# A change to a kernel

A Trainium2 kernel in raw Bass for eight cores. Each change is traced through the code before it is run; then its result is given, and at the end why.

## The inputs

From the reference program:

~~~python
kernel_name = 'mk_sandwich_d1_jaxref_1024_06d1b7'
~~~

The reference program's inputs, by name, type and shape, before any split over the cores:

~~~text
L0_attn_x: float32 [8, 2048, 1024]
L0_attn_in_proj_w: float32 [4096, 1024]
L0_attn_conv_w: float32 [2048, 1, 4]
L0_attn_conv_b: float32 [2048]
L0_attn_x_proj_w: float32 [33, 2048]
L0_attn_dt_proj_w: float32 [2048, 1]
L0_attn_dt_proj_b: float32 [2048]
L0_attn_A_log: float32 [2048, 16]
L0_attn_D: float32 [2048]
L0_attn_out_proj_w: float32 [1024, 2048]
L0_ffn_Wq: float32 [16, 1024, 64]
L0_ffn_Wk: float32 [16, 1024, 64]
L0_ffn_Wv: float32 [16, 8, 1024, 64]
L0_ffn_Wo: float32 [16, 8, 64, 1024]
L0_ffn_Wsel_v: float32 [16, 8, 1024]
L0_ffn_Wsel_o: float32 [16, 8, 1024]
L0_ffn_ln1_g: float32 [1024]
L0_ffn_ln1_b: float32 [1024]
L0_ffn_ln2_g: float32 [1024]
L0_ffn_ln2_b: float32 [1024]
L0_ffn_W1: float32 [1024, 4096]
L0_ffn_b1: float32 [4096]
L0_ffn_W2: float32 [4096, 1024]
L0_ffn_b2: float32 [1024]
~~~

## The kernel

This version passes the check below. Parts that the changes do not touch are left out, as marked.

~~~python
import numpy as np
import ml_dtypes
from contextlib import ExitStack
import concourse.bass as bass
import concourse.mybir as mybir
from concourse.bass_utils import run_bass_kernel_spmd
F32 = mybir.dt.float32
BF16 = mybir.dt.bfloat16
FP16 = mybir.dt.float16
AF = mybir.ActivationFunctionType
OP = mybir.AluOpType
AX = mybir.AxisListType
bf16 = ml_dtypes.bfloat16
S, D, DIN, NN = 2048, 1024, 2048, 16
ST, DC, KD = 16, 16, 8
TC, TW = 4, 512
HH, PP, EE, FF = 16, 64, 8, 4096
EPS = 1e-5
def _host_prep(inp):
# ... lines 20 to 29 left out
    for nm, key in [("convb", "L0_attn_conv_b"), ("dskip", "L0_attn_D"),
                    ("dtw", "L0_attn_dt_proj_w"), ("dtb", "L0_attn_dt_proj_b")]:
# ... lines 32 to 36 left out
    xp = np.asarray(inp["L0_attn_x_proj_w"], f)
# ... lines 38 to 75 left out
    for nm, key in [("lng1", "L0_ffn_ln1_g"), ("lnb1", "L0_ffn_ln1_b"),
                    ("lng2", "L0_ffn_ln2_g"), ("lnb2", "L0_ffn_ln2_b")]:
# ... lines 78 to 87 left out
def _build():
# ... lines 89 to 108 left out
    d_cosr = din("cosr", [128, S])
    d_sinr = din("sinr", [128, S])
# ... lines 111 to 116 left out
    d_w1b = nc.dram_tensor("w1b", [32, 128, 1024], BF16, kind="Internal").ap()
    d_w2b = nc.dram_tensor("w2b", [32, 128, 1024], BF16, kind="Internal").ap()
# ... lines 119 to 127 left out
    sbt = lambda name, shape, dt: es.enter_context(nc.sbuf_tensor(name, list(shape), dt))
# ... lines 129 to 132 left out
    c_id = sbt("c_id", [128, 128], BF16)
    c_id16 = sbt("c_id16", [128, 128], FP16)
    c_bT = sbt("c_bT", [128, 256], BF16)
    c_eps = sbt("c_eps", [128, 1], F32)
    xc_a = sbt("xc_a", [128, DC * S], BF16)
# ... lines 138 to 146 left out
    def mksem_after(new, old):
        semn[new], cnt[new] = semn[old], 0
        semb[new] = semb.get(old, 0) + cnt[old]
    mksem("qc", "ca", "qcx", *[f"ax{i}" for i in range(8)], *[f"bw{i}" for i in range(6)],
# ... lines 151 to 153 left out
    def inc(inst, name, k=1):
        inst.then_inc(semn[name], k)
        cnt[name] += k
        return cnt[name]
    def wge(eng, name, val):
        if val > 0:
            eng.wait_ge(semn[name], val + semb.get(name, 0))
    DMA_SEMS = set()
    def dma(eng, qname, out, in_):
        DMA_SEMS.add(qname)
        eng.dma_start(out=out, in_=in_).then_inc(semn[qname], 16)
        cnt[qname] += 16
        return cnt[qname]
# ... lines 167 to 172 left out
    sbd = lambda name, shape, dt: esSD.enter_context(nc.sbuf_tensor(name, list(shape), dt))
# ... lines 174 to 180 left out
    mid = sbd("mid", [128, 28 * TW], BF16)
# ... lines 182 to 187 left out
    diagB = [dgall[:, i * NN * 128:(i + 1) * NN * 128] for i in range(8)]
# ... lines 189 to 205 left out
    mksem("dtr0", "dtr1", "dd0", "dd1", "bx", "hp", "ysp", "uu", "ut", "ute", "sk", "dg", "hz",
          "ssr0", "ssr1", "xr0", "xr1", "ln", "lns", *CBS, "wo3",
          "wu", "tt", "te", "qe", "wr0", "wr1")
    NDI = TC * DC
    NG = NDI * NN
    NTOK = TC * 4
    chunk = lambda di: slice((di // DC) * TW, (di // DC + 1) * TW)
    xch = lambda di: xc_tile(di % DC)[:, chunk(di)]
    HT = S // 2
    wxt = ([dgall[:, (8 + j) * 1024:(9 + j) * 1024] for j in range(8)]
           + [w[:] for w in woD] + [srcbD[:]]
           + [xrD[:, 512 * j:512 * j + 512].bitcast(BF16) for j in range(2)] + [mid[:, 12320:13344]])
    WXS = [0, 1, 2, 2, 3, 3, 3, 3, 4, 4, 4, 4, 5, 5, 5, 5]
    xg = lambda i: (cb_sb if (i // 4) % 2 == 0 else dgall)[
        :, (i % 4) * 2048:(i % 4 + 1) * 2048].bitcast(F32)
    xng = [mid[:, 2 * TW * i:2 * TW * (i + 1)] for i in range(2)]
# ... lines 222 to 228 stand in the diff
    dpf = [sbd(f"dpf{j}", [128, DC], F32) for j in range(3)]
    dres = [sbd(f"dres{j}", [128, DC], F32) for j in range(2)]
    bnF = [sbd(f"bnF{i}", [128, 12], F32) for i in range(2)]
# ... lines 232 to 238 stand in the diff
    def bt_pe(t, h):
        wge(t, "xc", h + 1)
        wge(t, "ev", 16)
        for st in range(8):
            last = t.transpose(psTF[h][:, st * 16:(st + 1) * 16],
                               xp_sb[h][0:16, st * 128:(st + 1) * 128],
                               c_id[0:16, 0:16])
        inc(last, "bt")
    def xc_act(s, h):
        wge(s, "xp", h + 1)
        wge(s, "xc", inc(s.copy(xp_sb[h][0:65, :], psO[0:65, :]), "xc"))
# ... lines 250 to 257 stand in the diff
    for i in range(NTD):
        base = (i // 4 + 1) * DC * NN + 40 * (i % 4) + 16
        for k in range(16):
            ops.setdefault(base + 2 * k, []).append(("op", i, k))
        for nm, at in [("lnA", 33), ("xrm", 34), ("lnC", 36), ("lnD", 37), ("src", 39)]:
            ops.setdefault(base + at, []).append((nm, i, 0))
        gt = base + 43 + (7 - (base + 43)) % NN
        ops.setdefault(gt, []).append(("T", i, gt // NN))
        ops.setdefault(gt + 2, []).append(("Te", i, 0))
    for c in range(TC - 1):
        for m in range(16):
            g = (c + 1) * DC * NN + 188 + 4 * m
            ops.setdefault(g, []).append(("qk", c * 16 + m, 0))
            ops.setdefault(g + 1, []).append(("qk", c * 16 + m, 1))
            ops.setdefault(g + 3, []).append(("qke", c * 16 + m, 0))
    for g, nm in [(2, "xc"), (5, "bt"), (6, "be")]:
# ... lines 274 to 325 left out
    def rstd_act(s, b):
# ... lines 327 to 329 left out
        wge(s, "sf", inc(s.activation(nmD[b][:], nmD[b][:], AF.Identity,
                                      scale=rD[b][:, 0:1]), "sf"))
# ... lines 332 to 344 left out
    def op_act(s, nm, i):
# ... lines 346 to 354 left out
        elif nm == "src":
# ... lines 356 to 360 left out
            inc(s.activation(srcbD[:], xrD[:], AF.Identity, scale=rD[1][:, 0:1],
                             bias=nmD[1][:, 0:1]), "lns")
# ... lines 363 to 373 left out
    def dt_act(s, di):
# ... lines 375 to 378 left out
        wge(s, "sf", inc(s.activation(dt[:], dtr_b[(di // DC) % 2][:], AF.Exp,
                                      scale=c_dtw[:, di % DC:di % DC + 1],
                                      bias=c_dtb[:, di % DC:di % DC + 1]), "sf"))
# ... lines 382 to 404 left out
        for sb in range(4):
# ... lines 406 to 439 left out
    def diag_gp(gp, tc, sb, n2):
# ... lines 441 to 443 left out
        idb = bass.AP(c_id[:].tensor, c_id[:].offset, [c_id[:].ap[0], [0, 2], [1, 128]])
        bcol = bass.AP(c_bT[:].tensor, c_bT[:].offset + blk * 16 + n2 * 2,
                       [c_bT[:].ap[0], [1, 2], [0, 128]])
        inc(gp.tensor_tensor(o, idb, bcol, op=OP.mult), "dg")
    QS_CONST = 48
    HAL = []
    order = ([("bn", i) for i in range(6)] + [("rs", 0)] + [("xn", i) for i in range(4)]
             + [x for i in range(4) for x in (("T", i), ("Ev", i))]
             + [("bn", i) for i in range(6, 8)] + [("rs", 1)] + [("xn", i) for i in range(4, 8)]
             + [("bm", 0, 0)] + [x for i in range(4, 8) for x in (("T", i), ("Ev", i))]
             + [("bm", 0, 1)])
    extra = {3: [("bn", 8)], 4: [("bn", 9)], 5: [("bn", 10)], 6: [("bn", 11)],
             7: [("rs", 2)] + [("xn", i) for i in range(8, 12)] + [("bn", 12)],
             8: [("bn", 13)], 9: [("bn", 14), ("T", 8), ("T", 9), ("Ev", 8), ("Ev", 9)],
             10: [("bn", 15), ("T", 10), ("T", 11), ("Ev", 10), ("Ev", 11)],
# ... lines 459 to 465 stand in the diff
            order += [("bm", u, 0), ("bm", u, 1)]
# ... lines 467 to 475 stand in the diff
        for nm, *a in order:
            if nm == "T":
                i = a[0]
# ... lines 479 to 481 left out
                for k in range(8):
                    last = t.transpose(psTF[i % 2][:, k * 128:(k + 1) * 128],
                                       xng[i % 2][:, k * 128:(k + 1) * 128], c_id[:])
# ... lines 485 to 522 left out
    def _(s):
        wge(s, "qc", QS_CONST)
        wge(s, "sf", inc(s.activation(c_A, c_A, AF.Exp), "sf"))
        inc(s.activation(c_A, c_A, AF.Copy, scale=-1.0), "ca")
        for nm, *a in order:
            if nm == "rs":
# ... lines 529 to 532 left out
                wge(s, "sf", inc(s.activation(lvF[:, gs], var, AF.Ln, bias=c_eps[:]), "sf"))
                inc(s.activation(rF[:, gs], lvF[:, gs], AF.Exp, scale=-0.5), "rs")
            elif nm == "Ev":
                i = a[0]
                wge(s, "tn", i + 1)
                dst = bass.AP(act_a[:].tensor, act_a[:].offset + i * 128,
                              [act_a[:].ap[0], [S, 8], [1, 128]])
                inc(s.copy(dst, psTF[i % 2].rearrange("p (j c) -> p j c", j=8)), "ev")
            elif nm == "xs":
                u = a[0]
# ... lines 543 to 550 stand in the diff
                s.copy(x[:, 3:3 + HT], ps)
                if h == 0:
                    inc(s.copy(halF[:, 3 * m:3 * m + 3], ps[:, HT - 3:HT]), "sf")
                else:
                    wge(s, "sf", HAL[m])
                    s.copy(x[:, 0:3], halF[:, 3 * m:3 * m + 3])
                if h == 0:
                    HAL.append(cnt["sf"])
                inc(s.activation(caF[u % 2], ps, AF.Identity, scale=c_convw[:, 4 * m + 3:4 * m + 4],
                                 bias=c_convb[:, m:m + 1]), "t0")
            elif nm == "si":
# ... lines 562 to 567 stand in the diff
            elif nm == "be":
                be_act(s, 0)
            elif nm == "dt0":
# ... lines 571 to 573 left out
            elif nm == "ute0":
                ut_act(s, 0)
    @block.vector
    def _(v):
        wge(v, "qc", QS_CONST)
        v.memset(c_eps[:], EPS)
        src = c_dskip
        for j in range(3):
            wge(v, "vf", inc(v.tensor_copy(dpart[:], src), "vf"))
            wge(v, "vf", inc(v.tensor_copy(dpf[j][:], dpart[:]), "vf"))
            if j < 2:
                wge(v, "vf", inc(v.tensor_tensor(dres[j][:], src, dpf[j][:], op=OP.subtract),
                                 "vf"))
                src = dres[j][:]
        for dc in range(DC):
            for j in range(3):
                o = dc * 384 + j * 128
                last = v.tensor_scalar(ddA[:, o:o + 128], c_id[:], dpf[j][:, dc:dc + 1], None,
                                       op0=OP.mult)
        inc(last, "ddv")
        for nm, *a in order:
            if nm == "xn" and a[0] < 8:
# ... lines 596 to 598 left out
                    wge(v, "tn", i - 1)
                inc(v.tensor_scalar(xng[i % 2], xg(i), mvF[:, 2 * i:2 * i + 1], rF[:, i:i + 1],
                                    op0=OP.subtract, op1=OP.mult), "xn")
# ... lines 602 to 612 stand in the diff
                wge(v, f"ax{i % 8}", 16 * (i // 8 + 1))
                if i >= 2:
                    wge(v, "bn", i - 1)
                bn = bnF[i % 2]
                v.bn_stats(bn[:, 0:6], xg(i)[:, 0:512])
                wge(v, "vf", inc(v.bn_stats(bn[:, 6:12], xg(i)[:, 512:1024]), "vf"))
                inc(v.bn_aggr(mvF[:, 2 * i:2 * i + 2], bn[:]), "bn")
            elif nm == "cv":
# ... lines 621 to 627 stand in the diff
                for kk in range(3):
                    last = v.scalar_tensor_tensor(caF[u % 2], xsF[u % 2][:, kk:kk + HT],
                                                  c_convw[:, 4 * m + kk:4 * m + kk + 1],
                                                  caF[u % 2], op0=OP.mult, op1=OP.add)
                    if kk < 2:
                        wge(v, "vf", inc(last, "vf"))
                inc(last, "cv")
    @block.gpsimd
    def _(gp):
        for m in range(16):
            if m in (0, 2, 4):
                wge(gp, f"ax{(2, 5, 7)[m // 2]}", 16)
            dma(gp, f"bw{WXS[m]}", wxt[m], d_winpx[m])
            if m == 1:
                dma(gp, "qcx", xprojT_sb, d_xprojT)
        for nm, *a in order:
# ... lines 644 to 659 left out
        for dst, src in [(c_pk, d_cpk), (c_id, ident_bf), (c_id16, ident_16)]:
# ... lines 661 to 693 left out
    def _(s):
        for g in range(NG):
# ... lines 696 to 715 left out
            inc(s.activation(daD[g % NDA][:], dtD[di % 2][:], AF.Exp,
                             scale=c_A[:, dc * NN + n: dc * NN + n + 1]), "da")
# ... lines 718 to 785 left out
    def _(sync):
# ... lines 787 to 854 left out
        for tc in range(TC):
# ... lines 856 to 862 left out
        for _, _, fn, args in sorted(ev, key=lambda e: (e[0], e[1])):
            fn(*args)
    esSD.close()
# ... lines 866 to 873 stand in the diff
    big_a = sbt("big_a", [128, 16 * 1024], BF16)
    esGV = ExitStack()
    sbgv = lambda name, shape: esGV.enter_context(nc.sbuf_tensor(name, list(shape), BF16))
    gv_tm = sbgv("gv_tm", [128, S])
    gvo_f = sbgv("gvo_f", [128, S])
    c_sel = sbgv("c_sel", [128, 16 * 128])
    def wslots(u0, u1):
        if u0 < 16:
            ap = big_a[:, u0 * 1024:u1 * 1024]
        elif u0 < 32:
            ap = act_a[:, (u0 - 16) * 1024:(u1 - 16) * 1024]
        else:
            ap = xc_a[:, (u0 - 32) * 1024:(u1 - 32) * 1024]
        return ap.rearrange("p (u c) -> p u c", u=u1 - u0)
    wslot = lambda u: wslots(u, u + 1).squeeze(1)
    cosR = big_a[:, 0:4096].bitcast(F32)
    sinR = big_a[:, 4096:8192].bitcast(F32)
    rsc = [big_a[:, 8192 + j * 1024:9216 + j * 1024].bitcast(F32) for j in range(3)]
    nrm = big_a[0:16, 11264:15360].bitcast(F32)
# ... lines 893 to 904 left out
    patd = nc.inline_tensor(patnp, name="patN").ap()
    NSQ = 4
    esQ = ExitStack()
    sbq = lambda name, shape, dt: esQ.enter_context(nc.sbuf_tensor(name, list(shape), dt))
    psq = lambda name, shape, dt: esQ.enter_context(nc.psum_tensor(name, list(shape), dt))
# ... lines 910 to 920 left out
    c_pat = sbq("c_pat", [128, 6 * 16], BF16)
# ... lines 922 to 929 left out
    mhQ = wr[0:16, 12 * 1024:14 * 1024]
    psO2 = [psq(f"psO2_{i}", [128, 1024], F32) for i in range(2)]
    psSl = [psq(f"psSl{i}", [128, 512], F32) for i in range(2)]
# ... lines 933 to 949 stand in the diff
        wge(eng, "scv", NG)
        wge(eng, "hp", NG // 2)
        wge(eng, "ysp", NG // 2)
        wge(eng, "gy", NDI)
        wge(eng, "qe", QKE3)
        wge(eng, "te", 12)
        wge(eng, "ln", 36)
# ... lines 957 to 1004 stand in the diff
                    last = t.matmul(psSl[b % 2][:, j * 256:(j + 1) * 256],
                                    srcT(k)[:, st * 128:(st + 1) * 128],
# ... lines 1007 to 1009 left out
        elif nm == "op":
            i = a[0]
            if i >= 14:
                wge(t, "ln", 3 * (i - 2) + 2)
            for k in range(16):
                if i == 12 and k % 4 == 0:
                    wge(t, f"wr{k // 4}", 16)
                for hf in range(2):
                    last = t.matmul(psO2[i % 2][:, hf * 512:(hf + 1) * 512],
                                    xc_tile(k)[:, i * 128:(i + 1) * 128],
                                    wr[:, k * 1024 + hf * 512:k * 1024 + (hf + 1) * 512],
                                    start=(k == 0), stop=(k == 15))
# ... lines 1022 to 1029 stand in the diff
                if j == 0 and c >= 1:
                    wge(t, "ne" if part == 0 else "km", c)
                inc(t.matmul(psN[part][0:16, :], c_pat[:, PATOF[m] * 16:(PATOF[m] + 1) * 16],
                             sqQ[x % NSQ][:], start=(j == 0), stop=(j == 7)), "pt")
# ... lines 1034 to 1040 stand in the diff
                                   srQ[i % 2][:, k * 128:(k + 1) * 128], c_id[:])
            inc(last, "tt")
        elif nm == "qk":
            j = a[0]
            m = QKO[j]
            if j == 0:
                wge(t, "te", 16)
            wge(t, f"wq{m // 4}", 16)
            if j >= 4:
                wge(t, "qe", QKE3 + j - 3)
            for k in range(8):
                last = t.matmul(qkbank(j), wr[:, m * 1024 + k * 128:m * 1024 + (k + 1) * 128],
                                srcT(k)[:, cch(3)], start=(k == 0), stop=(k == 7))
            inc(last, "qk3")
    @block.tensor
    def _(t):
        d_done(t)
        for tok in order:
            q_pe(t, *tok)
    def rstdQ(s, b):
        wge(s, "sf", inc(s.activation(lvQ[b][:], mvQ[b][:, 1:2], AF.Ln, bias=c_eps[:]), "sf"))
        s.activation(rQ[b][:], lvQ[b][:], AF.Exp, scale=-0.5)
        wge(s, "sf", inc(s.activation(nmQ[b][:], mvQ[b][:, 0:1], AF.Copy, scale=-1.0), "sf"))
        wge(s, "sf", inc(s.activation(nmQ[b][:], nmQ[b][:], AF.Identity,
                                      scale=rQ[b][:, 0:1]), "sf"))
# ... lines 1066 to 1083 stand in the diff
            if b >= 2:
                wge(s, "tk", b - 1)
            s.copy(lgQ[b % 2][:], psSl[b % 2][:])
            inc(s.activation(sgQ[b % 2][:], psSl[b % 2][:], AF.Sigmoid), "sle")
        elif nm == "xrm":
            i = a[0]
            wge(s, "ln", 3 * i + 1)
            rstdQ(s, 0)
            wge(s, f"xr{i % 2}", 16 * (i // 2 + 1))
            inc(s.activation(xrQ[i % 2][:], xrQ[i % 2][:], AF.Identity,
                             bias=nmQ[0][:, 0:1]), "lns")
        elif nm == "src":
            i = a[0]
            wge(s, "ln", 3 * i + 3)
# ... lines 1098 to 1101 left out
            inc(s.activation(srQ[i % 2][:], xrQ[i % 2][:], AF.Identity, scale=rQ[1][:, 0:1],
                             bias=nmQ[1][:, 0:1]), "lns")
        elif nm == "Te":
            i = a[0]
            wge(s, "tt", i + 1)
            dst = bass.AP(act_a[:].tensor, act_a[:].offset + i * 128,
                          [act_a[:].ap[0], [S, 8], [1, 128]])
            inc(s.copy(dst, psT(i).bitcast(BF16).rearrange(
                "p (j c) -> p j c", j=8)), "te")
        elif nm == "qe":
            j = a[0]
            wge(s, "qk3", j + 1)
            inc(s.copy(role(QKO[j])[:, cch(3)], qkbank(j)), "qe")
# ... lines 1115 to 1120 stand in the diff
            inc(s.activation(mhQ, nrm, AF.Exp, scale=0.5, bias=nmk[0:16, :]), "mhr")
    @block.scalar
    def _(s):
# ... lines 1124 to 1144 stand in the diff
        inc(v.bn_aggr(mvQ[b][:], bnQ[:]), "ln")
    def q_dve(v, nm, *a):
        if nm == "rope":
            rope(v, *a)
        elif nm == "lnA":
            i = a[0]
            wge(v, "qo", i - 11)
            if i >= 13:
                wge(v, "ln", 3 * i)
            statsQ(v, psO2[i % 2], 0)
        elif nm == "lnC":
            i = a[0]
            wge(v, "lns", 2 * i + 1)
            inc(v.scalar_tensor_tensor(xrQ[i % 2][:], psO2[i % 2][:], rQ[0][:, 0:1],
                                       xrQ[i % 2][:], op0=OP.mult, op1=OP.add), "ln")
        elif nm == "lnD":
# ... lines 1161 to 1174 left out
            wge(v, "vf", inc(v.tensor_reduce(gm1[:], g8(lg[:]), axis=AX.X, op=OP.max), "vf"))
            wge(v, "vf", inc(v.tensor_tensor(g8(gsc[:]), g8(lg[:]), mb(gm1), op=OP.is_ge), "vf"))
            wge(v, "vf", inc(v.scalar_tensor_tensor(gsc[:], gsc[:], -1e30, lg[:],
                                                    op0=OP.mult, op1=OP.add), "vf"))
            wge(v, "vf", inc(v.tensor_reduce(gm2[:], g8(gsc[:]), axis=AX.X, op=OP.max), "vf"))
            wge(v, "vf", inc(v.tensor_tensor(g8(gsc[:]), g8(lg[:]), mb(gm2), op=OP.is_ge), "vf"))
# ... lines 1181 to 1191 left out
        elif nm == "km":
            c = a[0]
            wge(v, "pt", 16 * (c + 1))
            inc(v.tensor_reduce(kmx[0:16, c:c + 1], psN[1][0:16, :], axis=AX.X, op=OP.max), "km")
            if c == 3:
                wge(v, "km", 4)
                inc(v.tensor_reduce(nmk[0:16, :], kmx[0:16, :], axis=AX.X, op=OP.max), "km")
    @block.vector
    def _(v):
        d_done(v)
        for tok in order:
            q_dve(v, *tok)
    @block.gpsimd
    def _(gp):
        d_done(gp)
# ... lines 1207 to 1221 stand in the diff
                wge(sync, "lns", 2 * i - 2)
            dma(sync, f"xr{i % 2}", xrQ[i % 2][:], d_x[i * 128:(i + 1) * 128, :])
        def stores(i):
            wge(sync, "ln", 3 * i + 2)
            dma(sync, f"sx{i % 2}", d_x1sp[i * 128:(i + 1) * 128, :], xrQ[i % 2][:])
            wge(sync, "lns", 2 * i + 2)
# ... lines 1228 to 1233 stand in the diff
        xrq_ld(15)
        wge(sync, "qo", 4)
        for g in range(4):
# ... lines 1237 to 1241 left out
        dma(sync, "mh", d_mhat, mhQ)
    esQ.close()
    for new, old in zip([f"wl{j}" for j in range(16)],
                        [*CBS, *WOS, "dd0", "dd1", "dtr0", "dtr1"]):
        mksem_after(new, old)
# ... lines 1247 to 1265 left out
    mksem("vm", "sc", "ex", "av", "vp", "vv", "rl", "on", "one", "hq0", "hq1")
    NP, TP = 8, 256
    WLS = [f"wl{j}" for j in range(16)]
    mksem("gg", "om", "oa", "e1", "e2", "e3", "e5", "okp0", "okp1", "okp2", "okp3",
          "ok0", "ok1", "sr0", "sr1", "as0", "as1", "lnc")
    gix = lambda P, h, j: (P * HH + h) * 2 + j + 1
# ... lines 1272 to 1287 left out
    def om_dve(v, P, h):
        b = P // 2
        for j in range(2):
# ... lines 1291 to 1294 left out
            src = bass.AP(os_[:].tensor, os_[:].offset + h * 512 + (P % 2) * TP,
# ... lines 1296 to 1300 left out
    def ostk_ld(sync, b, h0, h1, sem):
        for hf in range(2):
            dma(sync, sem,
# ... lines 1304 to 1307 left out
    def _(gp):
        for nm in ("sx0", "sx1", "ssr0", "ssr1"):
# ... lines 1310 to 1315 left out
        for h in range(HH):
            if h >= 2:
                wge(gp, "vp", 16 * (h - 1))
            if h == 1:
                wge(gp, "sl", 8)
            dma(gp, f"fw{h % 2}", wvG[h % 2].rearrange("p (k c) -> p k c", k=8),
                d_wv[h].rearrange("k p c -> p k c"))
            for _ in range(3 if h >= 1 else 0):
                if casts:
                    dma(gp, *casts.pop(0))
    PCW, PCF = cnt["pcw"], cnt["pcf"]
    WV0 = cnt["fw0"] - 16 * 8
# ... lines 1328 to 1334 stand in the diff
            sem = f"hq{h % 2}"
# ... lines 1336 to 1342 stand in the diff
            src_k = [(role(4 + h // 8), (h % 8) * 16, 0, 16),
                     (role(6 + h // 8), (h % 8) * 16, 16, 16),
                     (role(12 + h // 4), (h % 4) * 32, 32, 32)]
            for dst, srcs in [(qT_aug[h % 2], src_q), (kT_aug[h % 2], src_k)]:
                for (srt, r0, d0, nr) in srcs:
                    dma(sync, sem, dst[d0:d0 + nr, :],
                        bass.AP(srt.tensor, srt.offset + r0 * srt.ap[0][0],
                                [[srt.ap[0][0], nr], [1, S]]))
            dma(sync, sem, qT_aug[h % 2][64:65, :], d_mhat[h:h + 1, :])
# ... lines 1352 to 1359 left out
        qk_ld(1)
        wge(sync, "gte", 8)
        dma(sync, "csel", c_sel[:], selpat)
# ... lines 1363 to 1369 stand in the diff
                o_spill(NQC * h - 1)
                if h + 1 < HH:
                    qk_ld(h + 1)
            if h == HH - 1:
                wge(sync, "vp", 16 * HH)
# ... lines 1375 to 1380 left out
            for qc in range(NQC - 1):
                o_spill(NQC * h + qc)
                if h == HH - 1 and qc == 0:
# ... lines 1384 to 1396 left out
    def _(t):
        wge(t, "qe", 64)
        def v_half(h, y):
            st, half = y // 2, y % 2
# ... lines 1401 to 1453 left out
        for x in range(NU + 2):
            if x == NU - 3:
                wge(t, "vm", 16 * HH)
                wge(t, "csel", 16)
                gates(t, 0, 0)
            if x < NU:
                scores(x)
                if x // UPH + 1 < HH:
# ... lines 1462 to 1465 left out
    def _(s):
        def recip(c):
            wge(s, "av", 8 * (c + 1))
            if c >= 2:
# ... lines 1470 to 1475 stand in the diff
                       psSl[b % 2][:, 0:128].bitcast(BF16)), "gte")
        for x in range(NU):
            wge(s, "sc", x + 1)
            if x >= NATT:
                wge(s, "av", x - NATT + 1)
            inc(s.activation(attT[x % NATT][:], psS[x % 2][:], AF.Exp, scale=0.125), "ex")
            if x % 8 == 3 and x >= 8:
                recip(x // 8 - 1)
# ... lines 1484 to 1492 stand in the diff
            gvap = bass.AP(gv_tm[:].tensor, gv_tm[:].offset + st * 128 + h * 8,
                           [gv_tm[:].ap[0], [0, 64], [1, 8]])
            vg = vgt[g % 2][:].rearrange("p (a e) -> p a e", e=8)
            inc(v.tensor_tensor(vg, psV[st % 2][:].rearrange("p (a e) -> p a e", e=8),
                                gvap, op=OP.mult), "vm")
            if st == 0 and h >= 2:
                wge(v, "av", UPH * (h - 1))
            wge(v, "vm", g + 1)
            with nc.allow_low_precision(reason="8-term expert sum, fp32 internal"):
                inc(v.tensor_reduce(v_aug[h % 2][:, st * 128:st * 128 + 64], vg,
                                    axis=AX.X, op=OP.add), "vv")
# ... lines 1504 to 1509 left out
        for st in range(16):
# ... lines 1511 to 1524 left out
    sbo = lambda name, shape, dt: esO.enter_context(nc.sbuf_tensor(name, list(shape), dt))
# ... lines 1526 to 1528 left out
    xO = [sbo(f"xO{i}", [128, D], F32) for i in range(2)]
# ... lines 1530 to 1536 left out
    mvO = sbo("mvO", [128, 2], F32)
    lvO = sbo("lvO", [128, 1], F32)
    rO = sbo("rO", [128, 1], F32)
    nmO = sbo("nmO", [128, 1], F32)
    psAcc = pso("psAcc", [128, 3 * 1024], F32)
    for new, old in zip(["ttH", "teH", "h1", "hr2", "h2", "f1", "f2", "f3", "f4", "f5", "f6", "fo",
# ... lines 1543 to 1545 left out
        mksem_after(new, old)
# ... lines 1547 to 1568 left out
    def evac_tr(s, i):
        wge(s, "ttH", i + 1)
        if i >= 4 and i % 4 == 0:
            wge(s, "h1", 32 * (i // 4))
        dst = alnT.rearrange("p (k c) -> p k c", k=8)[:, :, (i % 4) * 128:(i % 4 + 1) * 128]
        inc(s.copy(dst, psTr.rearrange("p (k c) -> p k c", k=8)), "teH")
# ... lines 1575 to 1623 left out
            inc(v.tensor_tensor(xO[b][:], xO[b][:], g1b[:], op=OP.mult), "vf")
# ... lines 1625 to 1630 left out
    def _(v):
# ... lines 1632 to 1634 left out
        for P in range(NP):
            for h in range(HH):
# ... lines 1637 to 1643 left out
                if P >= 1:
                    for tl, part in pieces.get(h, []):
                        epiO_v(v, 2 * (P - 1) + tl, part)
        for part in [1, 2, 4, 5]:
            epiO_v(v, 14, part)
        for part in [1, 2, 4, 5]:
            epiO_v(v, 15, part)
    def rstd(s, lv, mv, r, nm):
        wge(s, "sf", inc(s.activation(lv, mv[:, 1:2], AF.Ln, bias=c_eps[:]), "sf"))
# ... lines 1653 to 1671 stand in the diff
            if i >= 2:
                wge(sync, "e1", i - 1)
            dma(sync, f"sr{i % 2}", srcrl[i % 2][:], d_srcsp[i * 128:(i + 1) * 128, :])
# ... lines 1675 to 1677 left out
        def w_ld(j):
            wge(sync, "oa", oix(NP - 1, j, 1))
            src = d_w1b if j < 8 else d_w2b
            if j == 0:
                wge(sync, "pcf", PCF)
            dma(sync, WLS[j], wslots(4 * j, 4 * j + 4),
                src[(j % 8) * 4:(j % 8) * 4 + 4].rearrange("u p c -> p u c"))
        wge(sync, "on", NQC * HH)
# ... lines 1686 to 1775 left out
    def epiH_s(s, i, part):
        xb = xw[i % 2]
        if part == 0:
            wge(s, "f2", i + 1)
            rstd(s, lvH[:], mvH, rH[:], nmH[:])
            inc(s.activation(xb[:], xb[:], AF.Identity, scale=rH[:, 0:1],
                             bias=nmH[:, 0:1]), "f3")
            wge(s, "f3", i + 1)
        else:
            wge(s, "f4", i + 1)
            rstd(s, lvH[:], mvH, rH[:], nmH[:])
            inc(s.activation(xb[:], xb[:], AF.Identity, scale=rH[:, 0:1],
                             bias=nmH[:, 0:1]), "f5")
            wge(s, "f5", i + 1)
    @block.scalar
    def _(s):
        wge(s, "om", cnt["om"])
        for b in range(4):
            for m in range(32):
                gm = b * 32 + m
                wge(s, "h1", gm + 1)
                if b >= 1 and m == 0:
# ... lines 1798 to 1803 stand in the diff
                    epiH_s(s, 4 * b - 1, 1)
            for tl in range(4):
                if tl >= 1:
                    epiH_s(s, 4 * b + tl - 1, 0)
                if b < 3:
                    evac_tr(s, 4 * (b + 1) + tl)
# ... lines 1810 to 1831 left out
            wge(v, "vf", inc(v.tensor_tensor(xb[:], xb[:], g2b[:], op=OP.mult), "vf"))
            wge(v, "vf", inc(v.tensor_tensor(xb[:], xb[:], b2gb[:], op=OP.add), "vf"))
# ... lines 1834 to 1871 left out
        for nm in [n for n in cnt if n in DMA_SEMS]:
# ... lines 1873 to 1887 left out
~~~

## The check

Each version is built for the chip and then run in the instruction-level simulator with its race detector on. The run must end, and the outputs must be finite and agree with the reference within bounds. A version can fail by a data race, a semaphore race, a deadlock, NaN or inf, wrong values, a read of memory that it has not written, or a refusal by the build. The simulator fills memory that was never written with NaN and refuses most reads of bytes that still belong to an earlier tile.

## Change 1, to the kernel above

~~~diff
--- before.py
+++ after.py
@@ -222,7 +222,7 @@
     xsF = [midf(2048 + 2056 * i, 1028) for i in range(2)]
     caF = [midf(6160 + 2048 * i, 1024) for i in range(2)]
     xprojT_sb = mid[:, 10256:10256 + 16 * 65]
-    ddA = mid[:, 2048:2048 + DC * 384]
+    ddA = xc_a[:, 13 * S:16 * S]
     xp_sb = [mid[:, 11296:12320], sbd("xp_sb1", [128, HT], BF16)[:]]
     halF = sbd("halF", [128, 3 * DC], F32)
     dpart = sbd("dpart", [128, DC], BF16)
@@ -232,7 +232,6 @@
     mvF = sbd("mvF", [128, 2 * 16], F32)
     lvF = sbd("lvF", [128, 16], F32)
     rF = sbd("rF", [128, 16], F32)
-    bTF = sbd("bTF", [128, 64], F32)
     psTF = [psY[i][:].bitcast(BF16) for i in range(2)]
     psXA = [psXZ[:, 1024 * i:1024 * (i + 1)] for i in range(2)]
     hcols = lambda h: slice(h * HT, (h + 1) * HT)
@@ -250,8 +249,6 @@
         dma(s, "xps", d_xpd[:, hcols(h)], xp_sb[h][0:65, :])
     def be_act(s, h):
         wge(s, "bt", h + 1)
-        if h == 0:
-            s.copy(bTF[:], psTF[h][:, 0:64])
         inc(s.copy(c_bT[:, h * 128:(h + 1) * 128], psTF[h][:, 0:128]), "be")
     NTD = NTOK - 4
     ops = {}
@@ -459,7 +456,7 @@
              11: [("rs", 3)] + [("xn", i) for i in range(12, 16)] + [("wzc",)],
              13: [("T", 12), ("T", 13), ("Ev", 12), ("Ev", 13)],
              14: [("T", 14), ("T", 15), ("Ev", 14), ("Ev", 15)],
-             18: [("xc", 0)], 19: [("bt", 0)], 20: [("be", 0)], 21: [("dg0",)],
+             19: [("xc", 0)], 20: [("bt", 0)], 21: [("be", 0)], 22: [("dg0",)],
              27: [("dt0",), ("u0",)]}
     for u in range(32):
         if u > 0:
@@ -467,9 +464,10 @@
         order += [("xs", u)] + extra.get(u, []) + [("cv", u)]
         if u >= 1:
             order += [("si", u - 1)]
-        if u >= 2:
-            order += [("xp", u - 2)]
-    order += [("xp", 30), ("ut0",), ("si", 31), ("xp", 31), ("ute0",)]
+        lag = 3 if u < 20 else 4
+        if u >= lag and u != 20:
+            order += [("xp", u - lag)]
+    order += [("xp", 28), ("xp", 29), ("xp", 30), ("ut0",), ("si", 31), ("xp", 31), ("ute0",)]
     @block.tensor
     def _(t):
         wge(t, "qc", QS_CONST)
@@ -543,8 +541,6 @@
                 h, m = u // 16, u % 16
                 x, ps = xsF[u % 2], psXA[u % 2]
                 wge(s, "bm", u + 1)
-                if u == 0:
-                    wge(s, "ddw", 16)
                 if u >= 2:
                     wge(s, "cv", u - 1)
                     wge(s, "si", u - 1)
@@ -562,6 +558,8 @@
                 u = a[0]
                 h, m = u // 16, u % 16
                 wge(s, "cv", u + 1)
+                if u == 13:
+                    wge(s, "ddw", 16)
                 inc(s.activation(xc_tile(m)[:, hcols(h)], caF[u % 2], AF.Silu), "si")
             elif nm == "xc":
                 xc_act(s, 0)
@@ -602,11 +600,13 @@
             elif nm == "dg0":
                 wge(v, "be", 1)
                 wge(v, "xn", 16)
-                for n in range(NN):
-                    for sb in range(4):
-                        last = v.tensor_scalar(diagB[sb][:, n * 128:(n + 1) * 128], c_id[:],
-                                               bTF[:, sb * 16 + n:sb * 16 + n + 1], None,
-                                               op0=OP.mult)
+                for sb in range(4):
+                    idb = bass.AP(c_id[:].tensor, c_id[:].offset,
+                                  [c_id[:].ap[0], [0, NN], [1, 128]])
+                    bcol = bass.AP(c_bT[:].tensor, c_bT[:].offset + sb * 16,
+                                   [c_bT[:].ap[0], [1, NN], [0, 128]])
+                    last = v.tensor_tensor(diagB[sb].rearrange("p (n c) -> p n c", n=NN),
+                                           idb, bcol, op=OP.mult)
                 inc(last, "dg", 32)
             elif nm == "bn":
                 i = a[0]
@@ -621,7 +621,6 @@
                 u = a[0]
                 m = u % 16
                 if u == 0:
-                    wge(v, "ddw", 16)
                     v.memset(xsF[0][:, 0:3], 0.0)
                     wge(v, "vf", inc(v.memset(xsF[1][:, 0:3], 0.0), "vf"))
                 wge(v, "t0", u + 1)
@@ -866,8 +865,8 @@
     mksem("mh", "mhr", "fw0", "fw1", "os0", "os1", "csel", "eqr", "pat", "wsl",
           "qo", "qk3", "sl", "sle", "tk", "gt2", "gte", "sq", "pt", "ne", "km", "rp",
           "pcw", "pcf")
-    for new, old in zip(["wr2", "wr3", "wq0", "wq1", "wq2", "wq3"],
-                        [f"ax{i}" for i in range(6)]):
+    for new, old in zip(["wr2", "wr3", "wq0", "wq1", "wq2", "wq3", "rq", "gf"],
+                        [*[f"ax{i}" for i in range(6)], "sk", "dg"]):
         mksem_after(new, old)
     srcT = ln0T
     role = xc_tile
@@ -933,17 +932,19 @@
     psN = [psq(f"psN{i}", [128, 512], F32) for i in range(2)]
     PATOF = {0: 0, 1: 1, 2: 0, 3: 1, 8: 2, 9: 3, 10: 4, 11: 5,
              4: 0, 5: 1, 6: 0, 7: 1, 12: 2, 13: 3, 14: 4, 15: 5}
-    SQQ = [8, 9, 10, 11, 1, 3, 0, 2]
-    SQK = [12, 13, 14, 15, 5, 7, 4, 6]
-    sqlist = [(c, m) for c in range(TC) for m in SQQ + SQK]
+    SQM = [(0, 8), (0, 9), (0, 10), (0, 11), (1, 12), (1, 13), (1, 14), (1, 15),
+           (0, 1), (0, 3), (1, 5), (1, 7), (0, 0), (0, 2), (1, 4), (1, 6)]
+    sqlist = [(c, part, m) for c in range(TC) for part, m in SQM]
     QKO = [0, 2, 8, 9, 10, 11, 1, 3, 4, 6, 12, 13, 14, 15, 5, 7]
-    RPO = [(0, 0), (1, 0), (0, 1), (1, 1), (0, 2), (1, 2), (0, 3), (1, 3)]
+    RPO = [(0, c) for c in range(TC)]
     RPO = RPO + [(st_, c) for st_ in (2, 3) for c in range(TC)]
     RPS = [(0, 2), (4, 6), (1, 3), (5, 7)]
     rpix = {x: j + 1 for j, x in enumerate(RPO)}
     rope_of = {0: 0, 2: 0, 4: 1, 6: 1}
     cch = lambda c: slice(c * TW, (c + 1) * TW)
-    psT = lambda i: (psSl[i % 2][:] if i < 14 else psO2[i % 2][:, 0:512])
+    psT = lambda i: psO2[i % 2][:, (i - 12) // 2 * 512:((i - 12) // 2 + 1) * 512]
+    rscP = [gvo_f[:, j * 1024:(j + 1) * 1024].bitcast(F32) for j in range(2)]
+    rscP.append(big_a[:, 15360:16384].bitcast(F32))
     qkbank = lambda j: psO2[(j % 4) // 2][:, (j % 2) * 512:(j % 2 + 1) * 512]
     QKE3 = 16 * (TC - 1)
     def d_done(eng):
@@ -957,48 +958,34 @@
         wge(eng, "lns", 24)
         for nm in ("sx0", "sx1", "ssr0", "ssr1"):
             wge(eng, nm, 16 * 6)
-    order = [("sq4", 0), ("rope", 0, 0), ("op", 12), ("sq4", 1), ("pat4", 0), ("pat4", 1),
-             ("lnq", 0), ("rope", 1, 0), ("lnA", 12), ("op", 13), ("xrm", 12), ("sq4", 2),
-             ("lnC", 12), ("lnD", 12), ("pat4", 2), ("src", 12), ("sq4", 3), ("op", 14),
-             ("lnA", 13), ("xrm", 13), ("rope", 0, 1), ("lnC", 13), ("lnD", 13), ("pat4", 3),
-             ("km", 0), ("src", 13), ("sq4", 4), ("op", 15), ("pat4", 4), ("T", 12), ("Te", 12),
-             ("lnA", 14), ("xrm", 14), ("rope", 1, 1), ("lnC", 14), ("lnD", 14), ("src", 14),
-             ("T", 13), ("Te", 13), ("lnA", 15), ("xrm", 15), ("sq4", 5), ("pat4", 5),
-             ("lnq", 1), ("lnC", 15), ("lnD", 15), ("sel", 0), ("sel", 1), ("T", 14), ("Te", 14),
-             ("src", 15), ("T", 15), ("Te", 15), ("rope", 0, 2), ("selE", 0), ("selE", 1),
-             ("rope", 1, 2), ("tk", 0), ("tk", 1)]
-    x = 6
+    order = [("op", 12), ("sq4", 0), ("sq4", 1), ("sq4", 2), ("lnA", 12), ("op", 13),
+             ("xrm", 12), ("lnC", 12), ("lnD", 12), ("pat4", 0), ("pat4", 1), ("pat4", 2),
+             ("src", 12), ("lnA", 13), ("op", 14), ("xrm", 13), ("lnC", 13), ("lnD", 13),
+             ("src", 13), ("sel", 0), ("sel", 1), ("op", 15), ("lnA", 14), ("xrm", 14),
+             ("lnC", 14), ("T", 12), ("Te", 12), ("lnD", 14), ("src", 14), ("lnA", 15),
+             ("xrm", 15), ("lnC", 15), ("T", 13), ("Te", 13), ("lnD", 15), ("src", 15),
+             ("T", 14), ("Te", 14), ("T", 15), ("Te", 15), ("selE", 0), ("selE", 1),
+             ("ropeP", 0), ("ropeP", 1), ("ropeP", 2), ("ropeP", 3)]
+    sq = lambda x: [("sq4", x), ("pat4", x)]
+    more = {0: [("tk", 0), ("sel", 2), ("sel", 3)], 1: [("selE", 2), ("tk", 1), ("selE", 3)],
+            2: [("rope", 0, 0), ("sel", 4)], 3: [("tk", 2), ("sel", 5)] + sq(3),
+            4: [("lnq", 0), ("km", 0), ("selE", 4)], 5: [("tk", 3), ("selE", 5), ("sel", 6)] + sq(4),
+            6: [("rope", 0, 1), ("sel", 7)] + sq(5), 7: [("tk", 4), ("selE", 6)] + sq(6),
+            8: [("selE", 7)] + sq(7) + [("lnq", 1), ("km", 1)], 9: [("tk", 5)] + sq(8),
+            10: [("rope", 0, 2)] + sq(9), 11: [("tk", 6)] + sq(10),
+            12: sq(11) + [("lnq", 2), ("km", 2)], 13: [("tk", 7)] + sq(12),
+            14: [("rope", 0, 3)], 15: sq(13) + sq(14) + sq(15) + [("lnq", 3), ("km", 3), ("mh",)]}
     for j in range(16):
-        order += [("qk", j), ("qe", j)]
-        if j == 1:
-            order += [("rope", 0, 3)]
-        if j == 9:
-            order += [("rope", 1, 3)]
-        if j in (3, 8):
-            b = 2 if j == 3 else 4
-            order += [("sel", b), ("sel", b + 1), ("selE", b), ("selE", b + 1),
-                      ("tk", b), ("tk", b + 1)]
-        if j % 2 == 1 and x < 12:
-            order += [("sq4", x), ("pat4", x)]
-            if x == 7:
-                order += [("km", 1)]
-            if x == 9:
-                order += [("lnq", 2)]
-            if x == 11:
-                order += [("km", 2)]
-            x += 1
-    order += [("sq4", 12), ("pat4", 12), ("sel", 6), ("sq4", 13), ("pat4", 13), ("lnq", 3),
-              ("sel", 7), ("sq4", 14), ("pat4", 14), ("sq4", 15), ("pat4", 15), ("km", 3),
-              ("mh",), ("selE", 6), ("selE", 7), ("tk", 6), ("tk", 7)]
+        order += [("qk", j), ("qe", j)] + more[j]
     def q_pe(t, nm, *a):
         if nm == "sel":
             b = a[0]
             if b == 0:
                 wge(t, "wsl", 32)
-            if b < 2:
-                wge(t, "te", 13 + b)
-            else:
+            if b >= 2:
                 wge(t, "sle", b - 1)
+            if b >= 6:
+                wge(t, "te", 16)
             for j in range(2):
                 st = 2 * b + j
                 for k in range(8):
@@ -1022,8 +1009,8 @@
             inc(last, "qo")
         elif nm == "pat4":
             for x in range(4 * a[0], 4 * a[0] + 4):
-                c, part, j = x // 16, (x // 8) % 2, x % 8
-                m = sqlist[x][1]
+                c, part, m = sqlist[x]
+                j = [y for p_, y in SQM if p_ == part].index(m)
                 wge(t, "sq", x + 1)
                 if x == 0:
                     wge(t, "pat", 16)
@@ -1034,7 +1021,7 @@
         elif nm == "T":
             i = a[0]
             wge(t, "lns", 2 * i + 2)
-            wge(t, "ln", 3 * i + 2)
+            wge(t, "ln", 3 * (14 + i % 2) + 2)
             ps = psT(i).bitcast(BF16)
             for k in range(8):
                 last = t.transpose(ps[:, k * 128:(k + 1) * 128],
@@ -1066,18 +1053,18 @@
     def q_act(s, nm, *a):
         if nm == "sq4":
             for x in range(4 * a[0], 4 * a[0] + 4):
-                c, m = sqlist[x]
+                c, part, m = sqlist[x]
                 if x >= NSQ:
                     wge(s, "pt", x - NSQ + 1)
                 if m in rope_of:
-                    wge(s, "rp", rpix[(rope_of[m], c)])
+                    wge(s, "rp" if part == 0 else "rq", c + 1)
                 if c == 3:
                     wge(s, "qe", QKE3 + QKO.index(m) + 1)
                 inc(s.activation(sqQ[x % NSQ][:], role(m)[:, cch(c)], AF.Square), "sq")
         elif nm == "lnq":
             c = a[0]
-            wge(s, "pt", 16 * c + 8)
-            inc(s.activation(nrm[:, cch(c)], psN[0][0:16, :], AF.Ln), "ne")
+            wge(s, "pt", 16 * c + 16)
+            inc(s.copy(nrm[:, cch(c)], psN[0][0:16, :]), "ne")
         elif nm == "selE":
             b = a[0]
             wge(s, "sl", b + 1)
@@ -1115,6 +1102,7 @@
         elif nm == "mh":
             wge(s, "km", 5)
             wge(s, "ne", 4)
+            wge(s, "sf", inc(s.activation(nrm, nrm, AF.Ln), "sf"))
             wge(s, "sf", inc(s.activation(nmk[0:16, :], nmk[0:16, :], AF.Ln), "sf"))
             wge(s, "sf", inc(s.activation(nmk[0:16, :], nmk[0:16, :], AF.Copy, scale=0.5), "sf"))
             wge(s, "qk3", 16)
@@ -1124,21 +1112,23 @@
         d_done(s)
         for tok in order:
             q_act(s, *tok)
-    def rope(v, st_, c):
+    def rope_ops(eng, st_, c, sc, sem, done):
         a, b2 = (role(m)[:, cch(c)] for m in RPS[st_])
         if c == 3:
             for m in RPS[st_]:
-                wge(v, "qe", QKE3 + QKO.index(m) + 1)
-        wge(v, "eqr", 32)
+                wge(eng, "qe", QKE3 + QKO.index(m) + 1)
+        wge(eng, "eqr", 32)
+        inc(eng.tensor_tensor(sc[0], a, cosR[:, cch(c)], op=OP.mult), sem)
+        inc(eng.tensor_tensor(sc[1], a, sinR[:, cch(c)], op=OP.mult), sem)
+        wge(eng, sem, inc(eng.tensor_tensor(sc[2], b2, sinR[:, cch(c)], op=OP.mult), sem))
+        wge(eng, sem, inc(eng.tensor_tensor(a, sc[0], sc[2], op=OP.subtract), sem))
+        wge(eng, sem, inc(eng.tensor_tensor(sc[0], b2, cosR[:, cch(c)], op=OP.mult), sem))
+        inc(eng.tensor_tensor(b2, sc[1], sc[0], op=OP.add), done)
+    def rope(v, st_, c):
         if st_ >= 2:
             wge(v, "sq", 64)
         wge(v, "rp", rpix[(st_, c)] - 1)
-        inc(v.tensor_tensor(rsc[0], a, cosR[:, cch(c)], op=OP.mult), "vf")
-        inc(v.tensor_tensor(rsc[1], a, sinR[:, cch(c)], op=OP.mult), "vf")
-        wge(v, "vf", inc(v.tensor_tensor(rsc[2], b2, sinR[:, cch(c)], op=OP.mult), "vf"))
-        wge(v, "vf", inc(v.tensor_tensor(a, rsc[0], rsc[2], op=OP.subtract), "vf"))
-        wge(v, "vf", inc(v.tensor_tensor(rsc[0], b2, cosR[:, cch(c)], op=OP.mult), "vf"))
-        inc(v.tensor_tensor(b2, rsc[1], rsc[0], op=OP.add), "rp")
+        rope_ops(v, st_, c, rsc, "vf", "rp")
     def statsQ(v, src, b):
         v.bn_stats(bnQ[:, 0:6], src[:, 0:512])
         wge(v, "vf", inc(v.bn_stats(bnQ[:, 6:12], src[:, 512:1024]), "vf"))
@@ -1207,15 +1197,17 @@
         for m in range(2):
             dma(gp, "wsl", wselQ[:].rearrange("p (k c) -> p k c", k=8)[:, :, m * 128:(m + 1) * 128],
                 d_wsel[m].rearrange("p (k c) -> p k c", k=8))
+        for nm, *a in order:
+            if nm == "ropeP":
+                wge(gp, "rq", a[0])
+                rope_ops(gp, 1, a[0], rscP, "gf", "rq")
     @block.sync
     def _(sync):
         d_done(sync)
+        dma(sync, "pat", c_pat[:], patd)
         for g in (2, 3):
             dma(sync, f"wr{g}", wr[:, g * 4096:(g + 1) * 4096].rearrange("p (u c) -> p u c", u=4),
                 d_woutb[4 * g:4 * g + 4].rearrange("u p c -> p u c"))
-        dma(sync, "eqr", cosR, d_cosr)
-        dma(sync, "eqr", sinR, d_sinr)
-        dma(sync, "pat", c_pat[:], patd)
         def xrq_ld(i):
             if i >= 14:
                 wge(sync, f"sx{i % 2}", 16 * (i // 2))
@@ -1228,6 +1220,8 @@
             dma(sync, f"ssr{i % 2}", d_srcsp[i * 128:(i + 1) * 128, :], srQ[i % 2][:])
         xrq_ld(12)
         xrq_ld(13)
+        dma(sync, "eqr", cosR, d_cosr)
+        dma(sync, "eqr", sinR, d_sinr)
         stores(12)
         xrq_ld(14)
         stores(13)
@@ -1328,7 +1322,8 @@
     @block.sync
     def _(sync):
         wge(sync, "mh", 16)
-        wge(sync, "rp", 8)
+        wge(sync, "rp", 4)
+        wge(sync, "rq", 4)
         wge(sync, "qe", 64)
         wge(sync, "qk3", 16)
         def qk_ld(h):
@@ -1336,7 +1331,7 @@
             if h >= 2:
                 wge(sync, "sc", UPH * (h - 1))
             if h == 8:
-                wge(sync, "rp", 16)
+                wge(sync, "rp", 12)
             src_q = [(role(0 + h // 8), (h % 8) * 16, 0, 16),
                      (role(2 + h // 8), (h % 8) * 16, 16, 16),
                      (role(8 + h // 4), (h % 4) * 32, 32, 32)]
@@ -1363,7 +1358,7 @@
         for h in range(HH):
             if h == 12:
                 wge(sync, "pcw", PCW)
-                wge(sync, "rp", 16)
+                wge(sync, "rp", 12)
                 for j in range(4):
                     wo_ld(j)
             if h >= 1:
@@ -1470,6 +1465,7 @@
                 wge(s, "on", c - 1)
             wge(s, "sf", inc(s.activation(lnl[c % 2][:], psP[c % 2][64:128, :], AF.Ln), "sf"))
             inc(s.activation(rli[c % 2][:], lnl[c % 2][:], AF.Exp, scale=-1.0), "rl")
+        wge(s, "rq", 4)
         for b in range(8):
             wge(s, "gt2", b + 1)
             inc(s.copy(gvo_f[:, b * 256:(b + 1) * 256],
@@ -1484,9 +1480,10 @@
         recip(NU // 8 - 1)
     @block.vector
     def _(v):
-        wge(v, "tk", 8)
         def v_evac(h, st):
             g = 16 * h + st
+            if h == 0 and st % 2 == 0:
+                wge(v, "tk", st // 2 + 1)
             wge(v, "vp", g + 1)
             if g >= 2:
                 wge(v, "vv", g - 1)
@@ -1653,19 +1650,20 @@
         s.activation(r, lv, AF.Exp, scale=-0.5)
         wge(s, "sf", inc(s.activation(nm, mv[:, 0:1], AF.Copy, scale=-1.0), "sf"))
         wge(s, "sf", inc(s.activation(nm, nm, AF.Identity, scale=r), "sf"))
+    def epiO_s(s, i):
+        wge(s, "e2", i + 1)
+        if i >= 1:
+            wge(s, "e3", i)
+        rstd(s, lvO[:], mvO, rO[:], nmO[:])
+        inc(s.activation(xO[i % 2][:], xO[i % 2][:], AF.Identity, scale=rO[:, 0:1],
+                         bias=nmO[:, 0:1]), "e3")
     @block.scalar
     def _(s):
-        for i in range(16):
-            if i == 14:
-                wge(s, "om", gix(5, HH - 1, 1))
-                for k in range(4):
-                    evac_tr(s, k)
-            wge(s, "e2", i + 1)
-            if i >= 1:
-                wge(s, "e3", i)
-            rstd(s, lvO[:], mvO, rO[:], nmO[:])
-            inc(s.activation(xO[i % 2][:], xO[i % 2][:], AF.Identity, scale=rO[:, 0:1],
-                             bias=nmO[:, 0:1]), "e3")
+        for i in range(14):
+            epiO_s(s, i)
+        wge(s, "om", gix(5, HH - 1, 1))
+        for k in range(4):
+            evac_tr(s, k)
     @block.sync
     def _(sync):
         def src_ld(i):
@@ -1798,6 +1796,8 @@
                     wge(s, "h2", W2DONE(b - 1))
                 inc(s.activation(hidt(m), psH1[gm % 3][:], AF.Relu,
                                  bias=c_b1[:, m:m + 1]), "hr2")
+                if b == 0 and m in (2, 6):
+                    epiO_s(s, 14 + m // 6)
                 if b >= 1 and m == 3:
                     epiH_s(s, 4 * b - 1, 0)
                 if b >= 1 and m == 7:
~~~

### Trace

1. Hunks in order.
   - `ddA` moves to `xc_a[:, 13*S:16*S]`.
   - `bTF` goes, and `dg0` becomes four `tensor_tensor` instructions on `c_id` and `c_bT`.
   - `extra` shifts xc/bt/be/dg0 to 19..22, and the `xp` lag changes.
   - The `ddw` waits move to `si` at u == 13.
   - `rq` and `gf` alias `sk` and `dg`.
   - `sqlist` gains `part`; `RPO` shrinks to 12; `psT` moves to `psO2`; `rscP` is new.
   - The Q-phase `order` is rewritten with `more`.
   - `sel` and `T` waits, `lnq` (copy) and `mh` (Ln) change.
   - `rope_ops` is shared, with stage 1 on gpsimd.
   - Sync loads are reordered, and waits on `rp`, `rq` and `tk` change.
   - `epiO_s` for 14 and 15 moves into the H phase.

2. `ddA`: 16 * 384 = 6144 columns, and 3 * 2048 = 6144, so it fits. The first printed overwrite inside that range is `si` 13, writing `xc_tile(13)`, taking `xc_tile` as the S-wide slices of `xc_a` (its definition is left out). It now has `wge(s, "ddw", 16)`, and later `si` writes follow on the same engine. `xsF` and `caF` no longer overlap `ddA`, so the dropped waits at u == 0 guarded nothing that remains.

3. `dg0`: is each operand legal and written first? Both inputs are bf16 in SBUF, and `diag_gp` builds the same two patterns. `c_bT` columns 0:128 come from `be_act(s, 0)`, ordered by `wge(v, "be", 1)`. Column `sb*16 + n` matches the transposes' `st*16` layout. The increment of 32 is unchanged.

4. `xp` lag: u = 3 gives xp 0, u = 18 gives xp 15, u = 19 gives xp 16 after `("xc", 0)`, u = 20 gives none, u = 21 gives xp 17, and u = 31 gives xp 27. The tail adds 28..31. All 32 occur once and in order, with `xc` between 15 and 16.

5. Tokens 12..15. `psT` gives 12 -> `psO2[0]` first half, 13 -> `psO2[1]` first half, 14 and 15 the second halves. T 12 waits ln 3*14+2 = 44, which is lnC 14, the last reader of `psO2[0]`; T 13 waits 47, lnC 15.
   - Could src 14 overwrite `srQ[0]` before T 12 has read it? On ScalarE `("Te", 12)` stands before `("src", 14)` and waits tt 13. Te 13 stands before src 15 likewise. Closed.
   - Circular? Te 13 needs lnC 15, which needs lns 31 from xrm 15, issued before Te 13. No cycle.
   - `qk` 0 waits te 16, so all four quarters have been evacuated.

6. Rope on gpsimd: `rscP` uses both halves of `gvo_f` and `big_a` 15360:16384, past `nrm`'s end at 15360. Operands are SBUF only, which respects the Trainium skill's GPSIMD page rule that this engine has no PSUM access. Each dependent instruction waits on `gf`, and each new chunk waits on `rq`. The later `gvo_f` copy waits rq 4. Whether `sk` or `dg` is aliased again in left-out lines is not visible.

7. Sel chain through `more`. The lines are: PE `sel` b >= 2 waits sle b-1; `selE` b waits `wge(s, "sl", b + 1)` and, for b >= 2, `wge(s, "tk", b - 1)`. The `tk` handler's increment is left out, but the removed `wge(v, "tk", 8)` for eight calls, and the new `st // 2 + 1`, give one per call.
   - more[1]: selE 2 needs tk 1 (call 0, in more[0]); selE 3 needs tk 2 (call 1, just before it).
   - more[4]: selE 4 needs tk 3 (call 2, in more[3]).
   - more[5]: selE 5 needs tk 4 (call 3, just before it).
   - more[7]: selE 6 needs tk 5 (call 4, just before it).
   - more[8]: selE 7 needs tk 6, hence call 5. But `("tk", 5)` stands in `9: [("tk", 5)] + sq(8)`, later in `order`.

   Being later is not fatal by itself, because DVE walks the list separately. Question: can DVE reach tk 5 while ScalarE stands at selE 7?

8. DVE tokens between tk 4 and tk 5: more[8] is `[("selE", 7)] + sq(7) + [("lnq", 1), ("km", 1)]`, of which DVE takes only `("km", 1)`. That runs `wge(v, "pt", 16 * (c + 1))`, so pt must reach 32.
   - pt counts pattern matmuls, one per x. The 32nd is x = 31, in pat4 7, which waits `wge(t, "sq", x + 1)`, up to sq 32.
   - sq 29..32 come from `("sq4", 7)` on ScalarE, x = 28..31. In more[8] that token follows `("selE", 7)`.
   - All tokens of an engine run in list order through `for tok in order:`, and its queue does not pass a blocked wait.

   So ScalarE waits at selE 7 for tk 6. DVE waits at km 1 for pt 32. PE waits in pat4 7 for sq 29. tk 5 is behind km 1 and sq4 7 is behind selE 7. The cycle is closed on every schedule.

9. Could another increment supply either value? pt has only the `inc(t.matmul(psN...), "pt")` line, and x below 28 yields at most 28. `tk` before call 5 is 5, one short of 6. gpsimd's `rq` does not touch either. The earlier km 0 shows the contrast: in more[4] it waits pt 16 from sq(3) in more[3], before selE 4, so it passes.

10. The path up to there. sq4 3 needs rp 1 (rope 0,0 in more[2]) and rq 1 (gpsimd, free after eqr 32). Chunk 1 begins with pat4 4, waiting ne 1 from lnq 0 in more[4]. `psN` halves are separate tensors of one bank each, so the interleaved groups do not clear each other's bits. rope 0,1 in more[6] gives rp 2 before sq4 7. Execution therefore reaches more[8].

11. Remaining places, briefly. `mh` takes Ln of `nrm` after ne 4 and before the Exp, with a wait on `sf`. The left-out use of `rope` for stages 2 and 3 cannot be checked. `epiO_s` 14 and 15 come after `hr2` at m = 2 and 6, in a phase not reached.

12. Weighing: the printed data orderings in the early phases close, the riskiest being `srQ` reuse, closed by Te 12 before src 14. The certain fault is the three-engine cycle at more[8]: selE 7 -> tk 5 -> km 1 -> pat4 7 -> sq4 7 -> selE 7. The expected result is a hang in the Q phase, before any output is compared.

Verdict before the run: it deadlocks (chance of passing: 4 in 100).

### Result

The version deadlocked.

~~~text
DeadlockException: Deadlock detected!
simulate(): machine quiescent with 5 timeline(s) still parked — deadlock:
  Core 0: DVE waits for PE, PE waits for ACT, ACT waits for DVE.
  Core 0: DVE is stuck at I-24751 (EventSemaphore, just before kernel.py:1185): pt (Sem203) is 28 and must be >= 32. PE I-24092 (Matmult, kernel.py:1019) would add 1, but comes 1 instruction after I-24091, where PE is stuck; 35 more instructions would add to it.
  Core 0: PE is stuck at I-24091 (EventSemaphore, just before kernel.py:1019): sq (Sem202) is 28 and must be >= 29. ACT I-24447 (Activation, kernel.py:1063) would add 1, but comes 5 instructions after I-24442, where ACT is stuck; 35 more instructions would add to it.
  Core 0: ACT is stuck at I-24442 (EventSemaphore, just before kernel.py:1073): tk (Sem199) is 5 and must be >= 6. DVE I-24769 (TensorTensor, kernel.py:1179) would add 1, but comes 18 instructions after I-24751, where DVE is stuck; 2 more instructions would add to it.
  Core 0: PL is stuck at I-24884 (EventSemaphore, just before kernel.py:1121): qe (Sem182) is 57 and must be >= 58. ACT I-24460 (TensorCopy, kernel.py:1101) would add 1, but comes 18 instructions after I-24442, where ACT is stuck; 6 more instructions would add to it.
  Core 0: SP is stuck at I-24943 (EventSemaphore, just before kernel.py:164): mhr (Sem186) is 0 and must be >= 1. ACT I-24574 (Activation, kernel.py:1109) would add 1, but comes 132 instructions after I-24442, where ACT is stuck.
~~~

## Trying a fix

Steps 7 to 9 found this. `tk` stuck at 5 of 6 is `selE` 7, `pt` at 28 of 32 is `km` 1, and `sq` at 28 of 29 is `pat4` 7. The `more[8]` line set it off; `selE` 7 must follow `tk` 5, and `sq4` 7 must precede both.

~~~diff
--- before.py
+++ after.py
@@ -972,5 +972,5 @@
             4: [("lnq", 0), ("km", 0), ("selE", 4)], 5: [("tk", 3), ("selE", 5), ("sel", 6)] + sq(4),
             6: [("rope", 0, 1), ("sel", 7)] + sq(5), 7: [("tk", 4), ("selE", 6)] + sq(6),
-            8: [("selE", 7)] + sq(7) + [("lnq", 1), ("km", 1)], 9: [("tk", 5)] + sq(8),
+            8: sq(7) + [("lnq", 1), ("km", 1)], 9: [("tk", 5), ("selE", 7)] + sq(8),
             10: [("rope", 0, 2)] + sq(9), 11: [("tk", 6)] + sq(10),
             12: sq(11) + [("lnq", 2), ("km", 2)], 13: [("tk", 7)] + sq(12),
~~~

ScalarE now issues `sq4` 7 before it waits for `tk` 6, so `pt` reaches 32, `km` 1 passes and `tk` 5 runs. It needs only `selE` 5, long done. `sel` 7 already stands earlier, and `tk` 7 stays in `more[13]`, after `selE` 7. Counts and buffers are unchanged. The pool and sync waits hung on the same stall. What remains is a fault in the phases not yet reached, such as the moved `epiO_s` or the left-out stage 2 and 3 ropes. Chance of passing: 84 in 100.

The patched version passed the check.

The run confirms that the cycle is gone and that no second fault shows in the simulator; the patched version was not run on a chip. The patch cures the fault. It gives up `selE` 7's place ahead of `sq4` 7. "`sq4` 7 must precede both" is false: `("tk", 5)` at the head of `more[8]`, before `selE` 7, also breaks the cycle. `selE` 7 must run after call 5 of `tk`, but it need not stand after it in `order`, since the two are on different engines. "It needs only `selE` 5" guesses at the left-out `tk` handler.

## Why change 1 failed

The deciding rule comes from the code: TensorE, ScalarE and VectorE each walk `for tok in order:` in sequence, so a token behind a blocked wait cannot supply that wait.

Before the change each pair `selE` b, `selE` b + 1 stood after the `tk` tokens of the pair before it. `selE` 7 came in the tail, behind `tk` 5 and `km` 1. The change put `selE` 7 ahead of `sq4` 7 on ScalarE, with `tk` 5 behind `km` 1 on VectorE as before. `selE` 7 waits for `tk` 5, and `km` 1 waits, through `pat4` 7, for `sq4` 7, so neither engine can go on.

A chip would hang too: the waits are real semaphore waits in each engine's own instruction stream.

The trace in hindsight. The trace's verdict was right, by the true cause. Steps 7 and 8 decided it and hold, as do step 9's counts of 28 for `pt` and 5 for `tk`.

Step 7 inferred one `tk` increment per call, the handler being left out. The message bears it out: `tk` is at 5, a TensorTensor 18 instructions further would add 1, and 2 more would follow, eight in all.

Step 2 assumed the shape of `xc_tile` from left-out lines, and step 6 left later aliases of `sk` and `dg` open. The deadlock settles neither, though the patched version keeps both changes and passed. The stuck points confirm that execution reaches `more[8]`, as step 10 said. The trace named no second fault, and the run of the patched version showed none.

To carry over. When one shared token list is reordered for several engines, take each wait's exact count, find the token that supplies it, and check what that token's own engine must pass first, following the chain across all engines until it ends or closes.
